# A change to a kernel

A Trainium2 kernel in raw Bass. Each change is traced through the code before it is run; then its result is given, and at the end why.

## The inputs

From the reference program:

~~~python
kernel_name = 'mk_conv_seq_d1_conv_nhwc96_23ea7d'
_drawn_inputs = setup_inputs
def setup_inputs(seed: int = 0):
    np.random.seed(seed)
    _w = jnp.asarray
    def _rec_inputs():
        import jax
        import jax.numpy as jnp
        _gk = jax.random.key(seed)
        x = -0.0002221 + 1 * jax.random.normal(jax.random.fold_in(_gk, 1), (4, 256, 256, 96), jnp.float32)
        return x
    x = _rec_inputs()
    def _L0_conv_setup():
        import jax, jax.numpy as jnp
        import numpy as np
        EMBED = 96
        HEADS = 3
        KD = EMBED // HEADS
        WIN = 8
        SHIFT = 4
        EPS = 1e-06
        def _ln(x, g, b):
            m = jnp.mean(x, axis=-1, keepdims=True)
            v = jnp.mean(jnp.square(x - m), axis=-1, keepdims=True)
            return (x - m) * jax.lax.rsqrt(v + EPS) * g + b
        key = jax.random.key(seed)
        ks = jax.random.split(key, 8)
        d = EMBED
        s = 0.02
        def rn(k, shape):
            return jax.random.normal(k, shape, jnp.float32) * s
        return {'x': jax.random.normal(ks[0], (4, 256, 256, d), jnp.float32), 'ln1_g': jnp.ones((d,), jnp.float32), 'ln1_b': jnp.zeros((d,), jnp.float32), 'wq': rn(ks[1], (d, HEADS, KD)), 'bq': jnp.zeros((HEADS, KD), jnp.float32), 'wk': rn(ks[2], (d, HEADS, KD)), 'bk': jnp.zeros((HEADS, KD), jnp.float32), 'wv': rn(ks[3], (d, HEADS, KD)), 'bv': jnp.zeros((HEADS, KD), jnp.float32), 'wo': rn(ks[4], (HEADS, KD, d)), 'bo': jnp.zeros((d,), jnp.float32), 'ln2_g': jnp.ones((d,), jnp.float32), 'ln2_b': jnp.zeros((d,), jnp.float32), 'w1': rn(ks[5], (d, 4 * d)), 'b1': jnp.zeros((4 * d,), jnp.float32), 'w2': rn(ks[6], (4 * d, d)), 'b2': jnp.zeros((d,), jnp.float32)}
    _L0_conv_all = _L0_conv_setup()
    _L0_conv_in = {k: v for k, v in _L0_conv_all.items() if k in ('ln1_g', 'ln1_b', 'wq', 'bq', 'wk', 'bk', 'wv', 'bv', 'wo', 'bo', 'ln2_g', 'ln2_b', 'w1', 'b1', 'w2', 'b2', )}
    del _L0_conv_all
    return {
        "x": x,
        "L0_conv_ln1_g": _L0_conv_in["ln1_g"],
        "L0_conv_ln1_b": _L0_conv_in["ln1_b"],
        "L0_conv_wq": _L0_conv_in["wq"],
        "L0_conv_bq": _L0_conv_in["bq"],
        "L0_conv_wk": _L0_conv_in["wk"],
        "L0_conv_bk": _L0_conv_in["bk"],
        "L0_conv_wv": _L0_conv_in["wv"],
        "L0_conv_bv": _L0_conv_in["bv"],
        "L0_conv_wo": _L0_conv_in["wo"],
        "L0_conv_bo": _L0_conv_in["bo"],
        "L0_conv_ln2_g": _L0_conv_in["ln2_g"],
        "L0_conv_ln2_b": _L0_conv_in["ln2_b"],
        "L0_conv_w1": _L0_conv_in["w1"],
        "L0_conv_b1": _L0_conv_in["b1"],
        "L0_conv_w2": _L0_conv_in["w2"],
        "L0_conv_b2": _L0_conv_in["b2"],
    }
def setup_inputs(seed=0):
    import zlib
    import numpy as np
    out = dict(_drawn_inputs(seed))
    spreads = {'L0_conv_ln1_g': (1.0, 0.6),
     'L0_conv_ln1_b': (0.0, 0.8),
     'L0_conv_bq': (0.0, 0.8),
     'L0_conv_bk': (0.0, 0.8),
     'L0_conv_bv': (0.0, 0.372),
     'L0_conv_bo': (0.0, 0.1),
     'L0_conv_ln2_g': (1.0, 0.6),
     'L0_conv_ln2_b': (0.0, 0.8),
     'L0_conv_b1': (0.0, 0.423),
     'L0_conv_b2': (0.0, 0.1)}
    factors = {'L0_conv_wq': 8.0, 'L0_conv_wk': 8.0, 'L0_conv_wv': 8.0}
    for name, (base, spread) in spreads.items():
        noise = np.random.default_rng([zlib.crc32(name.encode()), seed]).standard_normal(out[name].shape)
        drawn = base * np.exp(spread * noise) if base else spread * noise
        out[name] = jnp.asarray(drawn.astype(out[name].dtype))
    for name, factor in factors.items():
        out[name] = (out[name] * factor).astype(out[name].dtype)
    return out
~~~

## The kernel

This version passes the check below. Parts that the changes do not touch are left out, as marked.

~~~python
from contextlib import ExitStack
import concourse.bass as bass
from concourse import mybir
FP32 = mybir.dt.float32
FP32R = mybir.dt.float32r
ALU = mybir.AluOpType
ACT = mybir.ActivationFunctionType
AXIS = mybir.AxisListType
IMAGES, HEIGHT, WIDTH, C = 4, 256, 256, 96
HEADS, KD, WIN, SHIFT = 3, 32, 8, 4
F = 4 * C
FCHUNKS = F // 128
EPS = 1e-6
SCALE = KD ** -0.5
P = 128
WROWS = IMAGES * HEIGHT // WIN
UNITS = 2 * WROWS
WINDOWS = WIDTH // WIN // 2
WT = WIN * WIN
TOK = WINDOWS * WT
TILES = TOK // P
QUADS = WINDOWS // 4
BATCH = 16
BATCH_ROWS = BATCH // 2
BATCHES = UNITS // BATCH
SLOTS = 2 * BATCH
ROW = WIDTH * C
SEG = WIN * C
ONES = C
LOAD_DMAS = (2, 6)
SHARES = TOK // 2
GROUP = 4 * C
AHEAD = 3
LN_GROUP = 4
LN_OPS = 9
LN_CALLS = 12
BLOCK = 32
CBLOCKS = C // BLOCK
TBLOCKS = P // BLOCK
RUN = TILES * BLOCK
RING = 4
SPLIT_STEPS = ((0, 0), (1, 0), (0, 1))
def swin_block(nc, x, ln1_g, ln1_b, wq, bq, wk, bk, wv, bv, wo, bo, ln2_g, ln2_b, w1, b1, w2, b2, out):
    x_rows = x.rearrange("b (g r) w c -> (b g) r (w c)", r=SHIFT)
    out_rows = out.rearrange("b (g r) w c -> (b g) r (w c)", r=SHIFT)
    with ExitStack() as ctx:
        def sb(name, *shape, dtype=FP32):
            return ctx.enter_context(nc.sbuf_tensor(name, list(shape), dtype))
        def sb_split(name, *shape):
            return [sb(f"{name}_{half}", *shape, dtype=FP32R) for half in ("upper", "lower")]
        def sem(name):
            return ctx.enter_context(nc.semaphore(name))
# ... lines 53 to 65 left out
        def flat_tile(t):
            return t.rearrange("p t c -> p (t c)")
        turned_dram = nc.dram_tensor("turned_rows", (RING, CBLOCKS, BLOCK, TBLOCKS, RUN), FP32, kind="Internal").ap()
        turned_early = gelu[1][:, 2, 0:SEG]
        turned_late = flat_tile(normed1[:, :, :])
# ... lines 71 to 100 left out
        psum = ctx.enter_context(nc.psum_tensor("psum", [P, 8, 512], FP32))
        S_BANKS = (1, 5, 4)
        PT_BANKS = (2, 7, 3)
        T_BANKS = (1, 2)
        QK_BANKS = (0, 2, 7, 0)
        PV_BANKS = (3, 6)
        V_BANKS = (6, 5)
        O_BANKS = (3, 6)
        UP_BANKS = ((4, 5, 1), (2, 7, 3))
        DOWN_BANKS = (0, 6)
# ... lines 111 to 147 left out
        attn_added = sem("attn_added")
# ... lines 149 to 152 left out
        h2_left = sem("h2_left")
# ... lines 154 to 157 left out
        up_done = sem("up_done")
        gelu_done = sem("gelu_done")
        down_done = sem("down_done")
        mlp_added = sem("mlp_added")
        N_WEIGHT_DMAS = 15
        block = ctx.enter_context(nc.Block())
        def batches(engine):
            slots = {engine: 0} if engine == mybir.EngineType.PE else None
            return nc.Fori(0, BATCHES, engines=(engine,), hint_back_edge=True, head_slot=slots)
        def wait_apart(eng, semaphore, count):
            eng.wait_ge(semaphore, count)
            eng.sem_inc(passed, 1)
# ... lines 170 to 184 left out
        def dram_and_sbuf(rows, row, half, slot):
            for group, col, first, n, width, at in pieces(row, half):
                dram = rows[group, :, col:col + n * width].rearrange("r (w e) -> w r e", e=width)
                yield dram, stream[first:first + 4 * n, slot, at:at + width]
        @block.sync
        def _(sp):
            for i, w in enumerate((wq, wk, wv)):
                sp.dma_start(qkv_raw[:, i, :], w.rearrange("c h d -> c (h d)")).then_inc(weights_in, 16)
            for i, b in enumerate((bq, bk, bv)):
                sp.dma_start(bias_rows[ONES:ONES + 1, i * C:(i + 1) * C],
                             b.rearrange("(a h) d -> a (h d)", a=1)).then_inc(weights_in, 16)
            sp.dma_start(bias_rows[ONES:ONES + 1, 3 * C:3 * C + F],
                         b1.rearrange("(a n) -> a n", a=1)).then_inc(weights_in, 16)
            sp.dma_start(w1_raw[:, :], w1).then_inc(weights_in, 16)
            for i, col in enumerate((ln1_g, ln1_b, ln2_g, ln2_b)):
                sp.dma_start(ln_cols[:, i:i + 1], col.rearrange("(c a) -> c a", a=1)).then_inc(weights_in, 16)
            sp.dma_start(w2_w[:, :, :], w2.rearrange("(j p) c -> p j c", p=P)).then_inc(weights_in, 16)
            sp.dma_start(b2_all[:, :], b2.partition_broadcast(P)).then_inc(weights_in, 16)
            sp.dma_start(wo_w[0:C, :], wo.rearrange("h d c -> (h d) c")).then_inc(weights_in, 16)
            def load(row, source_row, half):
                if not (isinstance(row, int) and row == 0):
                    wait_apart(sp, x_loaded[half], 16 * LOAD_DMAS[half] * row)
                slot = (2 * row + half) % SLOTS if isinstance(row, int) else (2 * row + half) & (SLOTS - 1)
                for dram, sbuf in dram_and_sbuf(x_rows, source_row, half, slot):
                    sp.dma_start(sbuf, dram).then_inc(x_loaded[half], 16)
            def store(row, half):
                wait_apart(sp, mlp_added, 2 * (2 * row + half + 1) + 1)
                slot = (2 * row + half) & (SLOTS - 1)
                for dram, sbuf in dram_and_sbuf(out_rows, row, half, slot):
                    sp.dma_start(dram, sbuf).then_inc(stored, 16)
            def send_turned(u, source, place):
                wait_apart(sp, h2_turned, u + 1)
                for cb in range(CBLOCKS):
                    sp.dma_start(turned_dram[place, cb].rearrange("c t x -> t c x"),
                                 source[:, RUN * cb:RUN * (cb + 1)]).then_inc(h2_left, 16)
            def fetch_turned(u, raw, place):
                wait_apart(sp, h2_left, 16 * CBLOCKS * (u + 1))
                sp.dma_start(raw, turned_dram[place].rearrange("b c t x -> (b c) (t x)"))\
                    .then_inc(h2_back[place % 2], 16)
            def fetch_late(u, place):
                for ready in h2T_ready:
                    wait_apart(sp, ready, u - 1)
                fetch_turned(u, raw_late[place % 2], place)
            def store_batch(batch_row):
# ... lines 229 to 232 left out
                send_turned(batch + 2, turned_early, 2)
                wait_apart(sp, pv_done, batch + BATCH)
                fetch_turned(batch + 2, raw_late[0], 2)
                send_turned(batch + 3, turned_late, 3)
                fetch_late(batch + 3, 3)
                with sp.Fori(0, 3) as q:
                    for n in range(RING):
                        store(batch_row + 2 * q + n // 2, n % 2)
                        send_turned(batch + 4 * q + n + 4, turned_late, n)
                        fetch_late(batch + 4 * q + n + 4, n)
                for row in (6, 7):
                    for half in (0, 1):
                        store(batch_row + row, half)
                wait_apart(sp, stored, 16 * sum(LOAD_DMAS) * (batch_row + BATCH_ROWS))
            for half in (0, 1):
                load(0, 0, half)
# ... lines 249 to 263 left out
        def _(pool):
# ... lines 265 to 268 left out
            def normalise_probs(u, buffer):
                pool.wait_ge(inv_ready, u + 1)
                for h in range(HEADS):
                    block_h = probs[:, buffer, h, :, :]
                    inv = prob_inv[:, h, :].unsqueeze(2).to_broadcast((P, TILES, WT))
                    nc.gpsimd.tensor_tensor(block_h, block_h, inv, ALU.mult).then_inc(probs_ready, 1)
            def unite_hT(u):
                pool.wait_ge(hT_copied, 2 * (u + 1))
                if not (isinstance(u, int) and u == 0):
                    pool.wait_ge(v_done, 2 * u)
                nc.gpsimd.tensor_tensor(hT[0:C, :], hT_split[0][0:C, :], hT_split[1][0:C, :], ALU.add)\
                    .then_inc(hT_united, 1)
            def finish_statistics(at, stats, first, units, mean_factor, mean, rstd):
                n = units * TILES
                def flat(t):
                    return t[:, first:first + units, :].rearrange("p u t -> p (u t)")
                def field(k):
                    return stats[:, first:first + units, :, k].rearrange("p u t -> p (u t)")
# ... lines 287 to 307 left out
            def finish1(call, u, first, units):
                pool.wait_ge(stats1_done, u + units)
                at = LN_OPS * call
                finish_statistics(at, stats1, first, units, -0.5, minus_mean[:, 0:units * TILES], rstd1)
                pool.wait_ge(ln_step, at + LN_OPS)
                nc.gpsimd.tensor_tensor(shift1[:, first:first + units, :], minus_mean[:, 0:units * TILES].rearrange("p (u t) -> p u t", t=TILES),
                                        rstd1[:, first:first + units, :], ALU.mult).then_inc(rstd1_ready, units)
            def finish2(call, u, first, units):
                pool.wait_ge(stats2_done, u + units)
                at = LN_OPS * call
                finish_statistics(at, stats2, first, units, 0.5,
                                  mean2[:, first:first + units, :].rearrange("p u t -> p (u t)"), rstd2)
                pool.wait_ge(ln_step, at + LN_OPS)
                pool.sem_inc(rstd2_ready, units)
            def normalise2(b, u, index):
                def per_tile(stat):
                    return stat[:, index, :].unsqueeze(2).to_broadcast((P, TILES, C))
                wait_apart(pool, rstd2_ready, u + 1)
                if index:
                    wait_apart(pool, h2_turned, u)
                nc.gpsimd.tensor_tensor(normed2[:, :, :],
                                        stream[:, u & (SLOTS - 1), :].rearrange("p (t c) -> p t c", c=C),
                                        per_tile(mean2), ALU.subtract).then_inc(centre_step, 1)
                pool.wait_ge(centre_step, AHEAD * b + index + 1)
                nc.gpsimd.tensor_tensor(normed2[:, :, :], normed2[:, :, :], per_tile(rstd2), ALU.mult)\
                    .then_inc(ln2_ready, 1)
            def copy_h2T_early(u, parity):
                wait_apart(pool, h2_back[parity], 8 * (u - parity) + 16)
                whole, upper, lower = raw_early[parity], h2T[parity][0][0:C, :], h2T[parity][1][0:C, :]
                nc.gpsimd.tensor_copy(upper, whole).then_inc(h2T_upper_early, 1)
                return whole, upper, lower
            def lower_early(b, u, parity, parts):
                whole, upper, lower = parts
                pool.wait_ge(h2T_upper_early, 2 * b + parity + 1)
                nc.gpsimd.tensor_tensor(lower, whole, upper, ALU.subtract).then_inc(h2T_ready[0], 1)
                pool.sem_inc(h2T_ready[1], 1)
            def copy_h2T_lower(b, j, u, parity):
                second = slice(SHARES, 2 * SHARES)
                wait_apart(pool, h2T_upper_done, 2 * (BATCH - 2) * b + 2 * (j - 2) + 2)
                nc.gpsimd.tensor_tensor(h2T[parity][1][0:C, second], raw_late[parity][:, second],
                                        h2T[parity][0][0:C, second], ALU.subtract).then_inc(h2T_ready[1], 1)
            def add_b2(u):
                wait_apart(pool, ln2_ready, u + 1)
                now = stream[:, u & (SLOTS - 1), :].rearrange("p (t c) -> p t c", c=C)
                nc.gpsimd.tensor_tensor(now, now, b2_all[:, :].unsqueeze(1).to_broadcast((P, TILES, C)),
                                        ALU.add).then_inc(b2_added, 1)
# ... lines 354 to 362 left out
            with batches(mybir.EngineType.Pool) as b:
# ... lines 364 to 384 left out
                        lower_early(b, batch, 0, copy_h2T_early(batch, 0))
                    if s == 12:
                        finish2(call + 5, batch + 6, 6, 2)
                    if s == 13:
                        lower_early(b, batch + 1, 1, copy_h2T_early(batch + 1, 1))
                    normalise_probs(batch + s + 1, (s + 1) % 2)
                for j in range(BATCH):
                    add_b2(batch + j)
                    if j < BATCH - 2:
                        copy_h2T_lower(b, j + 2, batch + j + 2, j % 2)
                    if j in (1, 3):
                        first = 8 + 2 * (j - 1)
                        finish2(call + 6 + j // 2, batch + first, first, LN_GROUP)
                    if j in (6, 9, 12):
# ... lines 399 to 404 left out
        def _(pe):
# ... lines 406 to 408 left out
            nc.tensor.matmul(psum[ONES:ONES + 1, 1, 0:F], ln_cols[:, 3:4], w1_raw[:, :],
                             start=True, stop=True).then_inc(bias_folded, 1)
            pe.wait_ge(weights_ready, 6)
            pe.wait_ge(consts_set, 4)
            def transpose_rows(normed, banks, g, done):
                for t in range(TILES // 2):
                    last = nc.tensor.transpose(psum[0:C, banks[g], t * P:(t + 1) * P],
                                               normed[:, g * (TILES // 2) + t, :], ident[:, :])
                last.then_inc(done, 1)
            def need(semaphore, count):
                if not (isinstance(count, int) and count <= 0):
                    pe.wait_ge(semaphore, count)
            def absent(u):
                return isinstance(u, int) and u < 0
            def transpose1(u, g):
                pe.wait_ge(ln1_ready, 2 * u + g + 1)
                if g == 0:
                    need(shift_done, HEADS * (u - 2) + 1)
                else:
                    need(qk_copied, 4 * (u - 1) + 2)
                transpose_rows(normed1, T_BANKS, g, t1_done)
            def project_qk(u, n):
                if n == 0:
                    pe.wait_ge(hT_copied, 2 * (u + 1))
                    need(qk_copied, 4 * u)
                elif n == 1:
                    need(pt_copied, HEADS * (u - 2) + 1)
                elif n == 2:
                    need(pt_copied, HEADS * (u - 2) + 2)
                else:
                    pe.wait_ge(qk_copied, 4 * u + 1)
                group, which = divmod(n, 2)
                for step, (w, h) in enumerate(SPLIT_STEPS):
                    last = nc.tensor.matmul(psum[0:C, QK_BANKS[n], :], qk_split[w][:, which, :],
                                            hT_split[h][:, group * SHARES:(group + 1) * SHARES],
                                            start=(step == 0), stop=(step == 2))
                last.then_inc(qk_done, 1)
# ... lines 446 to 459 left out
            def scores(u):
                pe.wait_ge(qk_copied, 4 * (u + 1))
                need(hT_copied, 2 * (u + 2) - 1)
                need(v_copied, 2 * (u + 1))
                need(shift_done, HEADS * u)
                for quad in range(QUADS):
                    for parity in range(2):
                        tile = 2 * quad + parity
                        for w in range(2):
                            at = (4 * quad + 2 * w + parity) * WT
                            for h in range(HEADS):
                                rows = slice(KD * h, KD * (h + 1))
                                last = nc.tensor.matmul(
                                    psum[WT * w:WT * (w + 1), S_BANKS[h], tile * WT:(tile + 1) * WT],
                                    qT[rows, at:at + WT], kT[rows, at:at + WT], start=True, stop=True)
                last.then_inc(scores_done, 1)
            def transpose_probs(u, h, buffer, first):
                pe.wait_ge(probs_ready, HEADS * u + h + 1)
                if h == 0:
                    pe.wait_ge(hT_copied, 2 * (u + 3))
                elif h == 1:
                    pe.wait_ge(qk_copied, 4 * (u + 1) + 3)
                elif not first:
                    pe.wait_ge(attn_added, 2 * u - 1)
                for quad in range(QUADS):
                    last = nc.tensor.transpose(
                        psum[:, PT_BANKS[h], quad * P:(quad + 1) * P],
                        probs[:, buffer, h, 2 * quad:2 * quad + 2, :].rearrange("p a k -> p (a k)"),
                        ident[:, :])
                last.then_inc(pt_done, 1)
            def attend(u, buffer, first):
                wait_apart(pe, pt_copied, HEADS * (u + 1))
                if not first:
                    wait_apart(pe, attn_added, 2 * u)
                for quad in range(QUADS):
                    for w in range(2):
                        at = (2 * quad + w) * WT
                        for parity in range(2):
                            keys = slice(WT * parity, WT * (parity + 1))
                            for h in range(HEADS):
                                last = nc.tensor.matmul(
                                    psum[KD * h:KD * (h + 1), PV_BANKS[parity], at:at + WT],
                                    v[keys, buffer, quad, w, KD * h:KD * (h + 1)],
                                    probsT[keys, h, quad, WT * w:WT * (w + 1)], start=True, stop=True)
                last.then_inc(pv_done, 1)
            def project_out(u, g):
                if g == 0:
                    pe.wait_ge(oT_copied, 2 * (u + 1))
                else:
                    pe.wait_ge(v_copied, 2 * (u + 2) + 1)
                for t in range(TILES // 2):
                    c = g * (TILES // 2) + t
                    for side in range(2):
                        last = nc.tensor.matmul(
                            psum[WT * side:WT * (side + 1), O_BANKS[g], t * C:(t + 1) * C],
                            oT[:, c * P + WT * side:c * P + WT * (side + 1)], wo_w[:, :],
                            start=True, stop=True)
                last.then_inc(o_done, 1)
            def attention_step(u, half, first):
                back, middle, front = u, u + 1, u + 2
                if not absent(middle):
                    scores(middle)
                if not absent(back):
                    for h in range(HEADS):
                        transpose_probs(back, h, half, first)
                if first:
                    wait_apart(pe, mlp_added, 2 * u + 1)
                if not absent(front):
                    project_qk(front, 0)
                    project_qk(front, 1)
                if not absent(back):
                    attend(back, half, first)
                if not absent(front):
                    project_qk(front, 2)
                    project_qk(front, 3)
                for g in range(2):
                    transpose1(u + 3, g)
                if not absent(front):
                    project_v(front)
                if not absent(back):
                    project_out(back, 0)
                    project_out(back, 1)
            def up(u, parity, part, steady):
                pe.wait_ge(h2T_ready[part], u + 1)
                if steady:
                    wait_apart(pe, gelu_done, 2 * FCHUNKS * u - FCHUNKS * (1 - part))
                for j in range(FCHUNKS):
                    for step, (w, h) in enumerate(SPLIT_STEPS):
                        last = nc.tensor.matmul(psum[:, UP_BANKS[part][j], :],
                                                w1_split[w][:, j * P:(j + 1) * P],
                                                h2T[parity][h][:, part * SHARES:(part + 1) * SHARES],
                                                start=(step == 0), stop=(step == 2))
                    last.then_inc(up_done, 1)
            def down(u, parity, steady):
                pe.wait_ge(gelu_done, 2 * FCHUNKS * (u + 1))
                for part in range(2):
                    if steady:
                        pe.wait_ge(mlp_added, 2 * u + part)
                    for t in range(TILES // 2):
                        c = part * (TILES // 2) + t
                        for j in range(FCHUNKS):
                            for side in range(2):
                                last = nc.tensor.matmul(
                                    psum[WT * side:WT * (side + 1), DOWN_BANKS[part], t * C:(t + 1) * C],
                                    gelu[parity][:, j, c * P + WT * side:c * P + WT * (side + 1)], w2_w[:, j, :],
                                    start=(j == 0), stop=(j == FCHUNKS - 1))
                    last.then_inc(down_done, 1)
            def mlp_step(u, parity):
                up(u, parity, 1, True)
                up(u + 1, 1 - parity, 0, True)
                down(u, parity, True)
            for u in range(-AHEAD, 0):
                attention_step(u, 0, False)
            with batches(mybir.EngineType.PE) as b:
                batch = b * BATCH
                attention_step(batch, 0, True)
                attention_step(batch + 1, 1, False)
                with pe.Fori(1, BATCH_ROWS) as r:
                    for half in (0, 1):
                        attention_step(batch + 2 * r + half, half, False)
                wait_apart(pe, shift_done, HEADS * (batch + BATCH + 1))
                wait_apart(pe, v_copied, 2 * (batch + BATCH + 2))
                wait_apart(pe, hT_copied, 2 * (batch + BATCH + AHEAD) - 1)
                up(batch, 0, 0, False)
                wait_apart(pe, hT_copied, 2 * (batch + BATCH + AHEAD))
                wait_apart(pe, qk_copied, 4 * (batch + BATCH + 2))
                wait_apart(pe, attn_added, 2 * (batch + BATCH))
                up(batch, 0, 1, False)
                up(batch + 1, 1, 0, True)
                down(batch, 0, False)
                with pe.Fori(0, BATCH // 2 - 1) as k:
                    mlp_step(batch + 2 * k + 1, 1)
                    mlp_step(batch + 2 * k + 2, 0)
                up(batch + BATCH - 1, 1, 1, True)
                down(batch + BATCH - 1, 1, True)
                pe.wait_ge(gelu_done, 2 * FCHUNKS * (batch + BATCH))
        @block.scalar
        def _(act):
            def absent(u):
                return isinstance(u, int) and u < 0
            def normalise1(u, index, g):
                if g == 0:
                    wait_apart(act, rstd1_ready, u + 1)
                    if not (isinstance(u, int) and u == 0):
                        wait_apart(act, t1_done, 2 * u)
                slot = u % SLOTS if isinstance(u, int) else u & (SLOTS - 1)
                for t in range(g * (TILES // 2), (g + 1) * (TILES // 2)):
                    last = nc.scalar.activation(normed1[:, t, :], stream[:, slot, t * C:(t + 1) * C], ACT.Identity,
                                                bias=shift1[:, index, t:t + 1], scale=rstd1[:, index, t:t + 1])
                last.then_inc(ln1_ready, 1)
            def copy_hT_upper(u, g):
                ordered = hT_split[0][0:C, :].rearrange("c (w k r) -> c k w r", w=WINDOWS, r=4)
                act.wait_ge(t1_done, 2 * u + g + 1)
                if g == 0 and not (isinstance(u, int) and u == 0):
                    act.wait_ge(hT_united, u)
                nc.scalar.activation(
                    ordered[:, 8 * g:8 * (g + 1), :, :],
                    psum[0:C, T_BANKS[g], :].rearrange("c (k w r) -> c k w r", k=8, r=4), ACT.Copy)\
                    .then_inc(hT_upper_copied, 1)
            def copy_qk(u, n):
                act.wait_ge(qk_done, 4 * u + n + 1)
                group, which = divmod(n, 2)
                nc.scalar.activation((qT, kT)[which][:, group * SHARES:(group + 1) * SHARES],
                                     psum[0:C, QK_BANKS[n], :], ACT.Copy).then_inc(qk_copied, 1)
            def copy_probsT(u, h):
                act.wait_ge(pt_done, HEADS * u + h + 1)
                nc.scalar.activation(probsT[:, h, :, :].rearrange("p q k -> p (q k)"),
                                     psum[:, PT_BANKS[h], :], ACT.Copy).then_inc(pt_copied, 1)
            def copy_v(u, buffer, g):
                act.wait_ge(v_done, 2 * u + g + 1)
                nc.scalar.activation(v[:, buffer, 2 * g:2 * g + 2, :, :].rearrange("p q w c -> p (q w c)"),
                                     psum[:, V_BANKS[g], 0:GROUP], ACT.Copy).then_inc(v_copied, 1)
            def exps(u, buffer, h):
                act.wait_ge(shift_done, HEADS * u + h + 1)
                block_p = probs[:, buffer, h, :, :]
                nc.scalar.activation(block_p, block_p, ACT.Exp, scale=SCALE).then_inc(exp_done, 1)
            def copy_oT(u, parity):
                act.wait_ge(pv_done, u + 1)
                ordered = oT[0:C, :].rearrange("c (k n a r) -> c a n k r", k=16, a=2, r=4)
                nc.scalar.activation(
                    ordered[:, parity, :, :, :],
                    psum[0:C, PV_BANKS[parity], :].rearrange("c (n k r) -> c n k r", k=16, r=4),
                    ACT.Copy).then_inc(oT_copied, 1)
            def attention_step(u, half, index):
                back, middle, front = u, u + 1, u + 2
                for g in range(2):
                    normalise1(u + 3, index, g)
                if not absent(back):
                    for h in range(HEADS):
                        copy_probsT(back, h)
                if not absent(front):
                    copy_qk(front, 0)
                    copy_qk(front, 1)
                if not absent(middle):
                    exps(middle, 1 - half, 0)
                if not absent(back):
                    copy_oT(back, 0)
                    copy_oT(back, 1)
                if not absent(middle):
                    exps(middle, 1 - half, 1)
                    exps(middle, 1 - half, 2)
                if not absent(front):
                    copy_qk(front, 2)
                for g in range(2):
                    copy_hT_upper(u + 3, g)
                if not absent(front):
                    copy_v(front, half, 0)
                    copy_v(front, half, 1)
                    copy_qk(front, 3)
            def gelus(u, parity, part):
                for j in range(FCHUNKS):
                    act.wait_ge(up_done, 2 * FCHUNKS * u + FCHUNKS * part + j + 1)
                    in_rows = gelu[parity][:, j, :].rearrange("p (t b i) -> p b t i", b=TBLOCKS, i=BLOCK)
                    nc.scalar.activation(
                        in_rows[:, 2 * part:2 * part + 2, :, :],
                        psum[:, UP_BANKS[part][j], :].rearrange("p (b t i) -> p b t i", b=2, i=BLOCK),
                        ACT.Gelu).then_inc(gelu_done, 1)
            def copy_h2T_upper(u, parity):
                act.wait_ge(h2_back[parity], 8 * (u - parity) + 16)
                for g in range(2):
                    tokens = slice(g * SHARES, (g + 1) * SHARES)
                    nc.scalar.activation(h2T[parity][0][0:C, tokens], raw_late[parity][:, tokens], ACT.Copy)\
                        .then_inc(h2T_upper_done, 1)
            act.wait_ge(rows_cleared, 5)
            act.dma_start(wo_w[ONES:ONES + 1, :], bo.rearrange("(a n) -> a n", a=1)).then_inc(weights_in, 16)
            act.wait_ge(consts_set, 4)
            nc.scalar.preload_act_table_set("natural_log_exp_and_others")
            for u in range(-AHEAD, 0):
                attention_step(u, u % 2, u + AHEAD)
            with batches(mybir.EngineType.Activation) as b:
                batch = b * BATCH
                nc.scalar.preload_act_table_set("natural_log_exp_and_others")
                with act.Fori(0, BATCH_ROWS) as r:
                    for half in (0, 1):
                        attention_step(batch + 2 * r + half, half, (2 * r + half + AHEAD) & (BATCH - 1))
                nc.scalar.preload_act_table_set("gelu_and_others")
                gelus(batch, 0, 0)
                with act.Fori(0, BATCH // 2 - 1) as k:
                    for odd in (0, 1):
                        j = 2 * k + odd
                        gelus(batch + j, odd, 1)
                        copy_h2T_upper(batch + j + 2, odd)
                        gelus(batch + j + 1, 1 - odd, 0)
                gelus(batch + BATCH - 2, 0, 1)
                gelus(batch + BATCH - 1, 1, 0)
                gelus(batch + BATCH - 1, 1, 1)
        @block.vector
        def _(dve):
            nc.vector.memset(minus_half[:, :], -0.5).then_inc(consts_set, 1)
            for rows in (qkv_w[C:P, :, :], wo_w[C:P, :], w1_w[C:P, :], hT[C:P, :], oT[C:P, :]):
                nc.vector.memset(rows, 0.0).then_inc(rows_cleared, 1)
            dve.wait_ge(rows_cleared, 5)
            for t in (hT, oT):
                nc.vector.memset(t[ONES:ONES + 1, :], 1.0).then_inc(consts_set, 1)
            dve.wait_ge(weights_in, 16 * (N_WEIGHT_DMAS + 1))
            nc.vector.tensor_scalar(qkv_w[0:C, :, :].rearrange("c i n -> c (i n)"),
                                    qkv_raw[:, :, :].rearrange("c i n -> c (i n)"),
                                    ln_cols[:, 0:1], None, ALU.mult).then_inc(weights_ready, 1)
            nc.vector.tensor_scalar(w1_w[0:C, :], w1_raw[:, :], ln_cols[:, 2:3], None, ALU.mult)\
                .then_inc(weights_ready, 1)
            dve.wait_ge(bias_folded, 1)
            dve.wait_ge(consts_set, 4)
            for upper, lower in (hT_split, *h2T):
                nc.vector.tensor_copy(upper[C:P, :], oT[C:P, :])
# ... lines 724 to 738 left out
            def slot_of(u):
                return u % SLOTS if isinstance(u, int) else u & (SLOTS - 1)
            def absent(u):
                return isinstance(u, int) and u < 0
            def statistics(u, index, stats, done):
                slot = slot_of(u)
                for c in range(TILES):
                    last = nc.vector.bn_stats(stats[:, index, c, :], stream[:, slot, c * C:(c + 1) * C])
                last.then_inc(done, 1)
            def statistics1(u, index, row, half):
                wait_apart(dve, x_loaded[half], 16 * LOAD_DMAS[half] * (row + 1))
                statistics(u, index, stats1, stats1_done)
            def copy_hT_lower(u, g):
                upper, lower = [half[0:C, :].rearrange("c (w k r) -> c k w r", w=WINDOWS, r=4)
                                for half in hT_split]
                dve.wait_ge(hT_upper_copied, 2 * u + g + 1)
                rows = slice(8 * g, 8 * (g + 1))
                nc.vector.tensor_tensor(
                    lower[:, rows, :, :],
                    psum[0:C, T_BANKS[g], :].rearrange("c (k w r) -> c k w r", k=8, r=4),
                    upper[:, rows, :, :], ALU.subtract).then_inc(hT_copied, 1)
            def maxima(u, h):
                if h == 0:
                    dve.wait_ge(scores_done, u + 1)
                nc.vector.tensor_reduce(
                    row_max[:, h, :], psum[:, S_BANKS[h], :].rearrange("p (t k) -> p t k", k=WT),
                    AXIS.X, ALU.max).then_inc(max_step, 1)
            def shift(u, buffer, h):
                dve.wait_ge(max_step, HEADS * u + h + 1)
                nc.vector.tensor_tensor(
                    probs[:, buffer, h, :, :], psum[:, S_BANKS[h], :].rearrange("p (t k) -> p t k", k=WT),
                    row_max[:, h, :].unsqueeze(2).to_broadcast((P, TILES, WT)),
                    ALU.subtract).then_inc(shift_done, 1)
            def sums(u, buffer, h):
                dve.wait_ge(exp_done, HEADS * u + h + 1)
                nc.vector.tensor_reduce(prob_sum[:, h, :], probs[:, buffer, h, :, :],
                                        AXIS.X, ALU.add).then_inc(sum_step, 1)
            def invert_sums(u):
                dve.wait_ge(sum_step, HEADS * (u + 1))
                if not (isinstance(u, int) and u == 0):
                    dve.wait_ge(probs_ready, HEADS * u)
                nc.vector.reciprocal(
                    prob_inv[:, :, :].rearrange("p h t -> p (h t)"),
                    prob_sum[:, :, :].rearrange("p h t -> p (h t)")).then_inc(inv_ready, 1)
            def add_into_stream(u, banks, g, added):
                part = stream[:, slot_of(u), g * GROUP:(g + 1) * GROUP]
                nc.vector.tensor_tensor(part, part, psum[:, banks[g], 0:GROUP], ALU.add).then_inc(added, 1)
            def add_attention(u, g):
                dve.wait_ge(o_done, 2 * u + g + 1)
                add_into_stream(u, O_BANKS, g, attn_added)
            def statistics2(u, index):
                wait_apart(dve, attn_added, 2 * (u + 1))
                statistics(u, index, stats2, stats2_done)
            def normalise2(u, index):
                wait_apart(dve, h2_turned, u)
                dve.wait_ge(rstd2_ready, u + 1)
                nc.vector.tensor_tensor(normed2[:, :, :],
                                        stream[:, slot_of(u), :].rearrange("p (t c) -> p t c", c=C),
                                        mean2[:, index, :].unsqueeze(2).to_broadcast((P, TILES, C)),
                                        ALU.subtract).then_inc(centre2_step, 1)
            def scale2(b, u, index):
                dve.wait_ge(centre2_step, (BATCH - AHEAD) * b + index - AHEAD + 1)
                nc.vector.tensor_tensor(normed2[:, :, :], normed2[:, :, :],
                                        rstd2[:, index, :].unsqueeze(2).to_broadcast((P, TILES, C)),
                                        ALU.mult).then_inc(ln2_ready, 1)
            def turn_h2(u, turned, first):
                dve.wait_ge(ln2_ready, u + 1)
                if not first:
                    wait_apart(dve, h2_left, 16 * CBLOCKS * u)
                nc.vector.transpose(turned.rearrange("p (b t i) -> p t b i", b=CBLOCKS, i=BLOCK),
                                    normed2[:, :, :].rearrange("p t (b i) -> p t b i", i=BLOCK))\
                    .then_inc(h2_turned, 1)
            def copy_h2T_lower(b, j, parity):
                first = slice(0, SHARES)
                dve.wait_ge(h2T_upper_done, 2 * (BATCH - 2) * b + 2 * (j - 2) + 1)
                nc.vector.tensor_tensor(h2T[parity][1][0:C, first], raw_late[parity][:, first],
                                        h2T[parity][0][0:C, first], ALU.subtract).then_inc(h2T_ready[0], 1)
            def add_mlp(u):
                dve.wait_ge(b2_added, u + 1)
                for g in range(2):
                    dve.wait_ge(down_done, 2 * u + g + 1)
                    add_into_stream(u, DOWN_BANKS, g, mlp_added)
            def attention_step(u, half):
                back, middle = u, u + 1
                if not absent(middle):
                    for h in range(HEADS):
                        maxima(middle, h)
                        shift(middle, 1 - half, h)
                    for h in range(HEADS):
                        sums(middle, 1 - half, h)
                    invert_sums(middle)
                for g in range(2):
                    copy_hT_lower(u + 3, g)
                if not absent(back):
                    for g in range(2):
                        add_attention(back, g)
            dve.sem_inc(mlp_added, 1)
            for u in range(AHEAD):
                statistics1(u, u, u // 2, u % 2)
            for u in range(-AHEAD, 0):
                attention_step(u, u % 2)
                if u == -AHEAD:
                    for n in range(AHEAD, AHEAD + LN_GROUP):
# ... lines 842 to 847 left out
                def whole_step(s):
                    attention_step(batch + s, s % 2)
                    statistics2(batch + s, s)
# ... lines 851 to 869 left out
                def mlp_step(j, parity, row, half):
                    normalise2(batch + j + 3, j + 3)
                    scale2(b, batch + j + 3, j + 3)
                    turn_h2(batch + j + 3, turned_late, False)
                    statistics1(batch + BATCH + AHEAD + j, AHEAD + j, batch_row + BATCH_ROWS + row, half)
                    copy_h2T_lower(b, j + 2, parity)
                    add_mlp(batch + j)
# ... lines 877 to 884 left out
_INS = ["x", "L0_conv_ln1_g", "L0_conv_ln1_b", "L0_conv_wq", "L0_conv_bq", "L0_conv_wk", "L0_conv_bk",
        "L0_conv_wv", "L0_conv_bv", "L0_conv_wo", "L0_conv_bo", "L0_conv_ln2_g", "L0_conv_ln2_b",
        "L0_conv_w1", "L0_conv_b1", "L0_conv_w2", "L0_conv_b2"]
def kernel(**inputs):
# ... lines 889 to 893 left out
    for name in _INS:
        a = np.ascontiguousarray(inputs[name])
        arrays[f"in_{name}"] = a
        args.append(nc.dram_tensor(f"in_{name}", a.shape, mybir.dt.from_np(a.dtype), kind="ExternalInput").ap())
    out = nc.dram_tensor("out", (IMAGES, HEIGHT, WIDTH, C), FP32, kind="ExternalOutput").ap()
# ... lines 899 to 902 left out
~~~

## The check

Each version is built for the chip and then run in the instruction-level simulator with its race detector on. The run must end, and the outputs must be finite and agree with the reference within bounds. A version can fail by a data race, a semaphore race, a deadlock, NaN or inf, wrong values, a read of memory that it has not written, or a refusal by the build. The simulator fills memory that was never written with NaN and refuses most reads of bytes that still belong to an earlier tile. The race detector takes semaphore waits and drains, with what follows from them, as order. Queue order serves between TensorE's matmuls and transposes, except in the row-tile case below; on another engine it does not order a compute instruction's write after an earlier compute instruction's read, whatever the distance. It also counts as data races, when nothing orders them, two engines on one PSUM bank and 32-partition quadrant, reads included; two matmuls from different row tiles of one tiling mode into one bank and quadrant; and two Pool instructions in which different Q7 cores both read or both write the same 16 partitions, the cores being counted from each operand's start partition. A wait on an engine's compute instruction covers its earlier compute instructions. Most reads of SBUF or PSUM bytes last written under another tensor's name are refused, padding included.

## Change 1, to the kernel above

~~~diff
--- before.py
+++ after.py
@@ -31,6 +31,7 @@
 SHARES = TOK // 2
 GROUP = 4 * C
 AHEAD = 3
+GELU_AHEAD = FCHUNKS + 1
 LN_GROUP = 4
 LN_OPS = 9
 LN_CALLS = 12
@@ -208,7 +209,7 @@
                 for dram, sbuf in dram_and_sbuf(x_rows, source_row, half, slot):
                     sp.dma_start(sbuf, dram).then_inc(x_loaded[half], 16)
             def store(row, half):
-                wait_apart(sp, mlp_added, 2 * (2 * row + half + 1) + 1)
+                wait_apart(sp, mlp_added, 2 * (2 * row + half + 1) + 2)
                 slot = (2 * row + half) & (SLOTS - 1)
                 for dram, sbuf in dram_and_sbuf(out_rows, row, half, slot):
                     sp.dma_start(dram, sbuf).then_inc(stored, 16)
@@ -237,8 +238,8 @@
                 fetch_late(batch + 3, 3)
                 with sp.Fori(0, 3) as q:
                     for n in range(RING):
+                        send_turned(batch + 4 * q + n + 4, turned_late, n)
                         store(batch_row + 2 * q + n // 2, n % 2)
-                        send_turned(batch + 4 * q + n + 4, turned_late, n)
                         fetch_late(batch + 4 * q + n + 4, n)
                 for row in (6, 7):
                     for half in (0, 1):
@@ -388,8 +389,10 @@
                     if s == 13:
                         lower_early(b, batch + 1, 1, copy_h2T_early(batch + 1, 1))
                     normalise_probs(batch + s + 1, (s + 1) % 2)
+                add_b2(batch)
                 for j in range(BATCH):
-                    add_b2(batch + j)
+                    if j < BATCH - 1:
+                        add_b2(batch + j + 1)
                     if j < BATCH - 2:
                         copy_h2T_lower(b, j + 2, batch + j + 2, j % 2)
                     if j in (1, 3):
@@ -473,24 +476,23 @@
                                     psum[WT * w:WT * (w + 1), S_BANKS[h], tile * WT:(tile + 1) * WT],
                                     qT[rows, at:at + WT], kT[rows, at:at + WT], start=True, stop=True)
                 last.then_inc(scores_done, 1)
-            def transpose_probs(u, h, buffer, first):
+            def transpose_probs(u, h, buffer):
                 pe.wait_ge(probs_ready, HEADS * u + h + 1)
                 if h == 0:
                     pe.wait_ge(hT_copied, 2 * (u + 3))
                 elif h == 1:
                     pe.wait_ge(qk_copied, 4 * (u + 1) + 3)
-                elif not first:
-                    pe.wait_ge(attn_added, 2 * u - 1)
+                else:
+                    pe.wait_ge(attn_added, 2 * u + 1)
                 for quad in range(QUADS):
                     last = nc.tensor.transpose(
                         psum[:, PT_BANKS[h], quad * P:(quad + 1) * P],
                         probs[:, buffer, h, 2 * quad:2 * quad + 2, :].rearrange("p a k -> p (a k)"),
                         ident[:, :])
                 last.then_inc(pt_done, 1)
-            def attend(u, buffer, first):
+            def attend(u, buffer):
                 wait_apart(pe, pt_copied, HEADS * (u + 1))
-                if not first:
-                    wait_apart(pe, attn_added, 2 * u)
+                wait_apart(pe, attn_added, 2 * u + 2)
                 for quad in range(QUADS):
                     for w in range(2):
                         at = (2 * quad + w) * WT
@@ -515,20 +517,20 @@
                             oT[:, c * P + WT * side:c * P + WT * (side + 1)], wo_w[:, :],
                             start=True, stop=True)
                 last.then_inc(o_done, 1)
-            def attention_step(u, half, first):
+            def attention_step(u, half, batch):
                 back, middle, front = u, u + 1, u + 2
                 if not absent(middle):
                     scores(middle)
                 if not absent(back):
                     for h in range(HEADS):
-                        transpose_probs(back, h, half, first)
-                if first:
-                    wait_apart(pe, mlp_added, 2 * u + 1)
+                        transpose_probs(back, h, half)
+                if batch is not None:
+                    wait_apart(pe, mlp_added, 2 * batch + 2)
                 if not absent(front):
                     project_qk(front, 0)
                     project_qk(front, 1)
                 if not absent(back):
-                    attend(back, half, first)
+                    attend(back, half)
                 if not absent(front):
                     project_qk(front, 2)
                     project_qk(front, 3)
@@ -539,10 +541,9 @@
                 if not absent(back):
                     project_out(back, 0)
                     project_out(back, 1)
-            def up(u, parity, part, steady):
+            def up(u, parity, part):
                 pe.wait_ge(h2T_ready[part], u + 1)
-                if steady:
-                    wait_apart(pe, gelu_done, 2 * FCHUNKS * u - FCHUNKS * (1 - part))
+                wait_apart(pe, gelu_done, 2 * FCHUNKS * u - FCHUNKS * (1 - part) + GELU_AHEAD)
                 for j in range(FCHUNKS):
                     for step, (w, h) in enumerate(SPLIT_STEPS):
                         last = nc.tensor.matmul(psum[:, UP_BANKS[part][j], :],
@@ -550,11 +551,10 @@
                                                 h2T[parity][h][:, part * SHARES:(part + 1) * SHARES],
                                                 start=(step == 0), stop=(step == 2))
                     last.then_inc(up_done, 1)
-            def down(u, parity, steady):
-                pe.wait_ge(gelu_done, 2 * FCHUNKS * (u + 1))
+            def down(u, parity):
+                pe.wait_ge(gelu_done, 2 * FCHUNKS * (u + 1) + GELU_AHEAD)
                 for part in range(2):
-                    if steady:
-                        pe.wait_ge(mlp_added, 2 * u + part)
+                    pe.wait_ge(mlp_added, 2 * u + part + 1)
                     for t in range(TILES // 2):
                         c = part * (TILES // 2) + t
                         for j in range(FCHUNKS):
@@ -564,35 +564,30 @@
                                     gelu[parity][:, j, c * P + WT * side:c * P + WT * (side + 1)], w2_w[:, j, :],
                                     start=(j == 0), stop=(j == FCHUNKS - 1))
                     last.then_inc(down_done, 1)
-            def mlp_step(u, parity):
-                up(u, parity, 1, True)
-                up(u + 1, 1 - parity, 0, True)
-                down(u, parity, True)
             for u in range(-AHEAD, 0):
-                attention_step(u, 0, False)
+                attention_step(u, 0, None)
             with batches(mybir.EngineType.PE) as b:
                 batch = b * BATCH
-                attention_step(batch, 0, True)
-                attention_step(batch + 1, 1, False)
-                with pe.Fori(1, BATCH_ROWS) as r:
+                with pe.Fori(0, BATCH_ROWS) as r:
                     for half in (0, 1):
-                        attention_step(batch + 2 * r + half, half, False)
+                        attention_step(batch + 2 * r + half, half, batch)
                 wait_apart(pe, shift_done, HEADS * (batch + BATCH + 1))
                 wait_apart(pe, v_copied, 2 * (batch + BATCH + 2))
                 wait_apart(pe, hT_copied, 2 * (batch + BATCH + AHEAD) - 1)
-                up(batch, 0, 0, False)
+                up(batch, 0, 0)
                 wait_apart(pe, hT_copied, 2 * (batch + BATCH + AHEAD))
                 wait_apart(pe, qk_copied, 4 * (batch + BATCH + 2))
-                wait_apart(pe, attn_added, 2 * (batch + BATCH))
-                up(batch, 0, 1, False)
-                up(batch + 1, 1, 0, True)
-                down(batch, 0, False)
-                with pe.Fori(0, BATCH // 2 - 1) as k:
-                    mlp_step(batch + 2 * k + 1, 1)
-                    mlp_step(batch + 2 * k + 2, 0)
-                up(batch + BATCH - 1, 1, 1, True)
-                down(batch + BATCH - 1, 1, True)
-                pe.wait_ge(gelu_done, 2 * FCHUNKS * (batch + BATCH))
+                wait_apart(pe, attn_added, 2 * (batch + BATCH) + 2)
+                with pe.Fori(0, BATCH // 2) as k:
+                    u = batch + 2 * k
+                    up(u, 0, 1)
+                    up(u + 1, 1, 0)
+                    down(u, 0)
+                    up(u + 1, 1, 1)
+                    with pe.If(k < BATCH // 2 - 1):
+                        up(u + 2, 0, 0)
+                    down(u + 1, 1)
+                pe.wait_ge(gelu_done, 2 * FCHUNKS * (batch + BATCH) + GELU_AHEAD)
         @block.scalar
         def _(act):
             def absent(u):
@@ -680,6 +675,7 @@
                     tokens = slice(g * SHARES, (g + 1) * SHARES)
                     nc.scalar.activation(h2T[parity][0][0:C, tokens], raw_late[parity][:, tokens], ACT.Copy)\
                         .then_inc(h2T_upper_done, 1)
+            act.sem_inc(gelu_done, GELU_AHEAD)
             act.wait_ge(rows_cleared, 5)
             act.dma_start(wo_w[ONES:ONES + 1, :], bo.rearrange("(a n) -> a n", a=1)).then_inc(weights_in, 16)
             act.wait_ge(consts_set, 4)
@@ -698,8 +694,8 @@
                     for odd in (0, 1):
                         j = 2 * k + odd
                         gelus(batch + j, odd, 1)
+                        gelus(batch + j + 1, 1 - odd, 0)
                         copy_h2T_upper(batch + j + 2, odd)
-                        gelus(batch + j + 1, 1 - odd, 0)
                 gelus(batch + BATCH - 2, 0, 1)
                 gelus(batch + BATCH - 1, 1, 0)
                 gelus(batch + BATCH - 1, 1, 1)
@@ -787,7 +783,7 @@
                 dve.wait_ge(o_done, 2 * u + g + 1)
                 add_into_stream(u, O_BANKS, g, attn_added)
             def statistics2(u, index):
-                wait_apart(dve, attn_added, 2 * (u + 1))
+                wait_apart(dve, attn_added, 2 * (u + 1) + 2)
                 statistics(u, index, stats2, stats2_done)
             def normalise2(u, index):
                 wait_apart(dve, h2_turned, u)
@@ -832,7 +828,8 @@
                 if not absent(back):
                     for g in range(2):
                         add_attention(back, g)
-            dve.sem_inc(mlp_added, 1)
+            dve.sem_inc(mlp_added, 2)
+            dve.sem_inc(attn_added, 2)
             for u in range(AHEAD):
                 statistics1(u, u, u // 2, u % 2)
             for u in range(-AHEAD, 0):
~~~

### Trace

1. The diff, in order.
- `GELU_AHEAD = 4`.
- `store`: wait on `mlp_added` raised by 1.
- SP loop: `send_turned` before `store` (`turned_dram`, `turned_late`, `h2_left`).
- Pool: `add_b2` runs one unit earlier (`stream`, `b2_added`).
- PE: `transpose_probs` and `attend` lose `first`; `attn_added` counts rise by 2.
- PE: `attention_step` waits `mlp_added` at `2 * batch + 2` in every step of the batch loop.
- PE: `up`, `down` always wait, with offsets; the loop is rolled, with a `pe.If`.
- ACT: `act.sem_inc(gelu_done, GELU_AHEAD)`; `gelus(batch + j + 1, 1 - odd, 0)` moves ahead of `copy_h2T_upper(batch + j + 2, odd)`.
- DVE: `statistics2` count up by 2; initial increments of 2 on `mlp_added` and `attn_added`.

2. Are the `mlp_added` counts consistent? The start value goes from 1 to 2. `store` of unit k waits 2(k+1)+2, so real adds are 2(k+1), as before. `down(u)` waits 2u+part+1, so real adds 2u+part-1: old wait 2u+part minus 1 is the same. At u=0 the waits are 1 and 2, met by the start value. The attention wait is 2·batch+2, real 2·batch, every add of the previous batch. These agree.

3. Are the `attn_added` counts consistent? The start value is 2. `transpose_probs` h=2 waits 2u+1, real 2u-1; at u=0 it waits 1 and passes. `attend` waits 2u+2, real 2u. `statistics2` and the wait before `up(batch, 0, 1)` also gain 2. No printed wait on this semaphore lacks the offset.

4. Are the `gelu_done` counts consistent? `up(0, 0, 0)` waits -3+4=1. `up(1, 1, 0)` waits 6-3+4=7, which is 4 plus the three of `gelus(0, 0, 0)`. `up(u, ., 1)` waits 6u+4, all of unit u-1. `down(0)` waits 10, both parts of unit 0. The closing wait carries the same 4. The UP banks are therefore evacuated before reuse.

5. PE order in the rolled loop. k=0: up(0,1), up(1,0), down(0), up(1,1), up(2,0), down(1). k=3: up(6,1), up(7,0), down(6), up(7,1), up(8,0), down(7). k=7: up(14,1), up(15,0), down(14), up(15,1), nothing under the `If`, down(15). That is the old order with every unit once. Parities 0 and 1 match even and odd units.

6. Does SP lose an order or block? For q=0, n=0 it sends unit 4, stores unit 0, fetches unit 4. The send waits `h2_turned` 5, from DVE `mlp_step(1)`, whose turn waits `h2_left` 48·4, covered by send 3. Unit 0's `add_mlp` precedes that on DVE, so `store` cannot block. Place 0 of `turned_dram` was last fetched for unit 0; `fetch_late` of unit 3 waited both `h2T_ready` at 2, so units 0 and 1 were consumed. For q=2, n=3 unit 15 is sent, then unit 11 stored. No order depended on the store's wait.

7. Pool: `add_b2(u)` waits `ln2_ready` u+1, so the normalise reads of that slot are finished. At j=0 it adds unit 1; at j=7 unit 8, normalised in DVE `mlp_step(5)`; at j=14 unit 15, from `mlp_step(12)`; j=15 adds none. Is there a cycle? Statistics of units 8 to 11 come from `finish2` at j=1 and of 12 to 15 at j=3, ahead of the steps that need them. `copy_h2T_lower` keeps `h2T_upper_done` and its own `h2T_ready[1]`. No cycle appears.

8. ACT order: can moving the copy deadlock? `copy_h2T_upper(j+2)` now follows `gelus(j+1, ., 0)`, needing `up(j+1, ., 0)`, which needs unit j+1's lower copy from DVE `mlp_step(j-1)`. PE issues up(j,1) and up(j+1,0) before down(j), and down(j-1) needs only unit j-2 added. Progress holds, at j=0 and at j=13 alike.

9. Do reads of `h2T[parity][0]` still precede its rewrite? `gelus(j, ., 1)` waits `up_done` of both parts of unit j, and remains ahead of the copy. That closes `h2T`.

10. Did the copy's wait order anything else? It was `act.wait_ge(h2_back[parity], 8 * (u - parity) + 16)`. For batch 0, j=0, u=2 it is `h2_back[0]` at 32, the landing of unit 2's fetch. That fetch follows `wait_apart(sp, h2_left, 16 * CBLOCKS * (u + 1))` at 144, so unit 2's three sends had finished reading their source. The source is `turned_early`, and `turned_early = gelu[1][:, 2, 0:SEG]`. The old order put this wait before `gelus(1, 1, 0)`; the new order puts it after.

11. What does `gelus(1, 1, 0)` write? For j=2, `gelu[1][:, 2, :]` viewed as t, b, i, blocks b=0 and 1: columns 128t to 128t+63 for every t. `SEG` is 768, so t=0 to 5 fall inside the sent bytes, on all 128 partitions. The memory is the same.

12. Does another path order it? `gelus(1, 1, 0)` waits `up_done` 7 to 9, from `up(1, 1, 0)`. That waits `h2T_ready[0]` at 2, raised by Pool's early copy of unit 1, whose `h2_back[1]` covers the fetch of unit 1, not send 2. It also waits `gelu_done` at 7, ACT itself. PE's waits around `up(batch, 0, 0)` are on `shift_done`, `v_copied`, `hT_copied`, `qk_copied` and `attn_added`, attention work on DVE and ACT. DVE first needs `h2_left` 144 in `turn_h2` of unit 3, inside `mlp_step(0)` after the attention steps, and neither `up(0, 0, 1)` nor `up(1, 1, 0)` waits on it. Even unit 2's turn being finished would not prove that the DMA had read its source; the Trainium skill (DMA: Bandwidth & Descriptors) gives the completion semaphore as the order. SP's `passed` increment is not waited on in printed lines.

13. Parts of `store_batch` and DVE's step list are left out, and no guess is made about them. The printed dependencies show send 2's read unordered against the Gelu write, repeating at each batch's unit 2.

14. Weighing: offsets, loop rolling, SP and Pool order hold. The moved `copy_h2T_upper` takes away the wait protecting `turned_early` from the odd Gelu buffer's first write. A happens-before detector would report it even if timing keeps the bytes right. The forecast is a data race in SBUF between the unit 2 send and ACT's Gelu write; an unseen wait is the remaining way to pass.

Verdict before the run: it fails with a data race (chance of passing: 14 in 100).

### Result

The version failed with a data race.

~~~text
RaceCondition: Single-core race (core 0)
WRITE(gelu_odd) without proper synchronization with prior op READ(gelu_odd) that updates h2_left to 112, but this WRITE only waited on h2_left >= 96. The prior op is SDMA packets on HWDGE queue of SP (qSPDynamicHW) engines 0,1,2,3 (#151 on engine 0).
Prior Instruction I-229 :  SP DMACopy out=[dt.float32@turned_rows_set+196608:[[256, 4], [1024, 32], [1, 256]]] in=[dt.float32@gelu_odd_set+2048:[[3072, 128], [1, 1], [1, 256]]] queue=qSPDynamicHW mode=Copy oob_is_err=True cce_op=AluOpType.bypass single_packet=False ant_dge_precooked=False  update:S[h2_left]+=16
Current Instruction I-4396 : ACT Activation wait:S[up_done]>=R[Activation_tmp_4393] out=[dt.float32@gelu_odd_set+2048:[[3072, 128], [32, 2], [128, 8], [1, 32]]] in=[dt.float32@psum_set+512:[[4096, 128], [1, 512]], 0, 1, 0] func=ActivationFunctionType.Gelu  update:S[gelu_done]++1
~~~

## Trying a fix

Steps 10 to 12 found this: the message's `gelu_odd` write (I-4396) races send 2's read of `turned_early`; only `h2_left` 96, sends 0 and 1, was ordered. The odd buffer's Gelu needs `h2_left` 144 on ACT, `16 * CBLOCKS * (batch + 3)`; waiting there keeps the moved copy.

~~~diff
--- before.py
+++ after.py
@@ -695,4 +695,6 @@
                         j = 2 * k + odd
                         gelus(batch + j, odd, 1)
+                        if odd == 0:
+                            wait_apart(act, h2_left, 16 * CBLOCKS * (batch + 3))
                         gelus(batch + j + 1, 1 - odd, 0)
                         copy_h2T_upper(batch + j + 2, odd)
~~~

At 144, all three packets groups of send 2 have read `turned_early`, and every later odd Gelu follows the wait on ACT. SP waits for the same 144 in `fetch_turned` before send 3, so uncounted increments follow counted ones. The old order waited for more at this place, so a deadlock is unlikely. The remaining risk is a second fault of the change that this one hid, perhaps through a left-out alias or in the offset counts. Chance of passing: 77 in 100.

The patched version passed the check.

The run confirms that the race is gone and that none took its place; the patched version was not run on a chip. The patch cures the fault: ACT cannot start a batch's first odd Gelu until send 2 has been read out, and the moved copy stays. It gives up a possible overlap, since chunks 0 and 1 of that Gelu also wait, though only chunk 2 shares the sent bytes. At later k the wait is already met.

## Why change 1 failed

The deciding rule comes from the Trainium skill's page "DMA: Bandwidth & Descriptors": a DMA's full completion semaphore is what gives the order. Before the change, the wait on `h2_back[0]` in `copy_h2T_upper(batch + 2, 0)` protected these lines, through unit 2's fetch. A chip has the same missing order, so Gelu values could be sent in place of turned LayerNorm rows. Whether the timing ever allows that was not run.

The trace in hindsight. The trace's forecast was right. Steps 10 to 12 decided it, and they hold: the moved wait, the shared columns and the remaining chain that reaches only unit 1's fetch.

Step 8 is false in one place. It takes unit j+1's lower copy "from DVE `mlp_step(j-1)`" and says progress holds "at j=0 and at j=13 alike". At j = 0 that copy is Pool's `lower_early(b, batch + 1, 1, ...)`, as step 12 states. Absence of deadlock is unaffected.

Step 13 left the omitted lines open, and step 14 named an unseen wait as the remaining way to pass. The message settles it: no such wait reached the write. The patched version's pass bears out the rest of the change as well, the offsets, the rolled loop and the SP and Pool order included, but only together. That the failing version's race repeats in later batches was not run.

To carry over. When an instruction that follows a semaphore wait is moved, with its wait, behind others on the same engine, check whether that wait also protected memory that those others touch, here a DMA source aliased onto the Gelu buffer.
